# A change to a kernel

A Trainium2 kernel in raw Bass. Each change is traced through the code before it is run; then its result is given, and at the end why.

## The inputs

From the reference program:

~~~python
kernel_name = 'mk_decoder_postln_d1_seqx_r8_4ce92a'
~~~

The reference program's inputs, by name, type and shape:

~~~text
x: float32 [16, 64, 256]
ctx_512: float32 [16, 64, 64]
L0_attn_slope_rate: float32 [16, 1, 1]
L0_attn_w_qkv: float32 [256, 6144]
L0_attn_w_gate: float32 [256, 2048]
L0_attn_w_out: float32 [2048, 256]
L0_attn_rms_weight: float32 [2048]
L0_xattn_Wc: float32 [256, 256]
L0_xattn_bc: float32 [256]
L0_ffn_Wg: float32 [8, 256]
L0_ffn_w1: float32 [8, 704, 256]
L0_ffn_w3: float32 [8, 704, 256]
L0_ffn_w2: float32 [8, 256, 704]
~~~

## The kernel

This version passes the check below. Parts that the changes do not touch are left out, as marked.

~~~python
from contextlib import ExitStack
import concourse.bass as bass
import concourse.mybir as mybir
from concourse.alu_op_type import AluOpType as ALU
ACT = mybir.ActivationFunctionType
F32 = mybir.dt.float32
F32R = mybir.dt.float32r
I32 = mybir.dt.int32
U32 = mybir.dt.uint32
AX_X = mybir.AxisListType.X
P = 128
BATCHES, SEQ, HID = 16, 64, 256
T = BATCHES * SEQ
KT = HID // P
TT = T // P
H, D = 16, 128
HALF = 512
TH = HALF // P
PAIRS = H // 2
STEPS = 2 * H
GROUPS, HD = 4, 16
XH = GROUPS * 4
CTX = GROUPS * HD
VW = 2 * HD + 2
ROWS = 32
NR = P // ROWS
E, INTER = 8, 704
ITILES = -(-INTER // P)
HB = INTER // 2
SLOTS = 3
# ... lines 31 to 36 stand in the diff
TABLE = MAX_TILES + 2
EPS_RMS = 1e-6
EPS_LN = 1e-5
def decoder_layer(nc, d):
    with ExitStack() as ctx:
        def sb(name, shape, dt=F32):
            return ctx.enter_context(nc.sbuf_tensor(name, shape, dt))
        def psum(name):
            return ctx.enter_context(nc.psum_tensor(name, [P, 512], F32))
        def sem(name):
            return ctx.enter_context(nc.semaphore(name))
        acc = sb("acc", [P, TT, HID])
# ... lines 49 to 52 left out
        before = sb("before", [P, P])
        mhalf = sb("mhalf", [P, TT])
        eps_ln = sb("eps_ln", [P, 1])
        off1 = sb("off1", [P, TT])
        off2 = sb("off2", [P, TT])
# ... lines 58 to 64 stand in the diff
            wf_h.append(split_sb(f"wf_h{i}", F32R))
            wf_l.append(split_sb(f"wf_l{i}", F32R))
        splits.close()
        x1T = [sb(f"x1T_{i}", [P, KT, P]) for i in range(2)]
        prob = [sb(f"prob{i}", [P, XH, SEQ]) for i in range(2)]
        probT = [sb(f"probT{i}", [P, 4, P]) for i in range(2)]
        xoT = sb("xoT", [P, KT, P])
        x2T = sb("x2T", [P, KT, P])
        z2 = [sb(f"z2_{i}", [P, HID]) for i in range(2)]
        xo = sb("xo", [P, HID])
        x2 = sb("x2", [P, TT, HID])
        k_all = sb("k_all", [P, BATCHES, 2, P])
        v_all = sb("v_all", [P, BATCHES, GROUPS, VW])
        wc = sb("wc", [P, KT, HID])
        wg = sb("wg", [P, KT, E])
        bc = sb("bc", [P, HID])
        st1 = sb("st1", [P, TT, 6])
        mv1 = sb("mv1", [P, TT, 2])
        rs1 = sb("rs1", [P, TT])
        st2 = sb("st2", [P, TT, 6])
        mv2 = sb("mv2", [P, TT, 2])
        rs2 = sb("rs2", [P, TT])
        pmax = sb("pmax", [P, XH])
        prec = sb("prec", [P, XH])
        ms = sb("ms", [P, TT])
        zero = sb("zero", [P, HID])
        numbers = sb("numbers", [P, TABLE])
        base = sb("base", [P, E])
        best = sb("best", [P, TT, E])
        best_at = sb("best_at", [P, TT, E], U32)
        chosen = sb("chosen", [P, TT, 2])
# ... lines 96 to 101 stand in the diff
        lower = sb("lower", [P, TT])
        upper = sb("upper", [P, TT])
        ratio = sb("ratio", [P, TT])
# ... lines 105 to 109 left out
        tiles_of = sb("tiles_of", [P, E])
# ... lines 111 to 124 left out
        free_at = sb("free_at", [P, E], I32)
        seen = sb("seen", [P, 3])
        steps = sb("steps", [P, 2], I32)
# ... lines 128 to 137 stand in the diff
        ctx_rows = early("ctx_rows", [P, BATCHES, CTX])
        x_raw = early("x_raw", [P, KT, T])
        xh = early("xh", [P, KT, T], F32R)
        xl = early("xl", [P, KT, T], F32R)
        wa_raw = [early(f"w{a}_raw", [P, KT, 3, D]) for a in range(2)]
        wv_raw = early("wv_raw", [P, KT, 2, D])
# ... lines 144 to 161 left out
        o_sq = [early(f"o_sq{i}", [P, HALF]) for i in range(2)]
        sq_acc = early("sq_acc", [P, T])
# ... lines 164 to 171 left out
        y_rows = [sb(f"y_rows{i}", [P, HID]) for i in range(2)]
# ... lines 173 to 180 left out
        ps_s, ps_o, ps_y0, ps_y1 = (psum(n) for n in ("ps_s", "ps_o", "ps_y0", "ps_y1"))
# ... lines 182 to 196 left out
        s_zero = sem("sums_zeroed")
        s_hi = sem("hi_made")
        s_wasp = [sem(f"w{a}_split") for a in range(2)]
        s_wvsp = sem("wv_split")
        s_wosp = sem("wo_split")
        s_pq, s_pk, s_pg, s_pv = sem("q_projected"), sem("k_projected"), sem("g_projected"), sem("v_projected")
        s_q, s_k, s_g, s_v = sem("q_ready"), sem("k_ready"), sem("g_ready"), sem("v_ready")
        s_s, s_p, s_o, s_go, s_sq = sem("scores_done"), sem("p_ready"), sem("o_done"), sem("go_ready"), sem("o_squared")
        s_sqa = sem("squares_added")
# ... lines 206 to 211 left out
        s_zt, s_xz, s_rc = sem("zero_tile"), sem("x_sorted_zeroed"), sem("routing_constants")
        s_xr, s_yz = sem("x_rows_loaded"), sem("y_sorted_zeroed")
        s_kz, s_vz = sem("k_zeroed"), sem("v_zeroed")
        s_kl, s_cl, s_wl = sem("k_loaded"), sem("ctx_loaded"), sem("cross_weights_loaded")
        s_va = sem("v_arranged")
# ... lines 217 to 230 left out
        s_slots, s_scat, s_ordered = sem("slots_ready"), sem("rows_scattered"), sem("slots_ordered")
# ... lines 232 to 235 left out
        s_ew = sem("expert_weights_loaded")
        s_wf = [sem(f"chunk_loaded{i}") for i in range(2)]
        s_wfh, s_wfl = sem("chunk_high_made"), sem("chunk_low_made")
        s_sth, s_stl = [[sem(f"chunk_{n}_stored{i}") for i in range(2)] for n in ("high", "low")]
# ... lines 240 to 248 left out
        s_yst = [sem(f"y_stored{i}") for i in range(2)]
# ... lines 250 to 279 left out
        def one(t, i):
            return t[0:1, i:i + 1] if isinstance(i, int) else t[0:1, bass.ds(i, 1)]
        @block.sync
        def _(sp):
            def load_wa(i, a):
                sp.dma_start(wa_raw[a][:, :, :, :], d["wa"][2 * i + a]).then_inc(s_wa[a], 16)
            def load_wv(i):
# ... lines 287 to 328 stand in the diff
                             ).then_inc(s_x[c], 16)
                if c == 0:
                    load_wa(0, 0)
                    load_wv(0)
# ... lines 333 to 382 stand in the diff
            for e in range(SLOTS):
                load_expert(e)
            sp.wait_ge(s_tab, 1)
            for e in range(SLOTS, E):
                free = sp.value_load(free_at[0:1, e - SLOTS:e - SLOTS + 1], min_val=1, max_val=MAX_TILES + 1)
                sp.wait_ge(s_yd, free)
                load_expert(e)
            for t0, t1 in ((0, TT // 2), (TT // 2, TT - 2), (TT - 2, TT)):
                sp.wait_ge(s_x3, t1)
                sp.dma_start(d["out"].rearrange("(t p) n -> p t n", p=P)[:, t0:t1, :],
                             acc[:, t0:t1, :]).then_inc(s_out, 16)
            sp.wait_ge(s_out, 48)
        @block.scalar
        def _(act):
            act.dma_start(slope[:, :], d["slope"].to_broadcast([P, H])).then_inc(s_slope, 16)
# ... lines 398 to 411 left out
            def high(s):
                a, c = s // 2, s % 2
                nc.scalar.activation(go_h[a][:, c * HALF:(c + 1) * HALF], go[s % 2][:, :], ACT.Copy).then_inc(s_gh, 1)
            def step(it, s, first):
                n = 4 * it + s
                par = s % 2
                act.wait_ge(s_pq, n + 1)
                if not (first and s < 2):
                    act.wait_ge(s_s, n - 1)
                nc.scalar.activation(qT[par][:, :], ps_q[:, :], ACT.Silu).then_inc(s_q, 1)
                if s < 2:
                    values(4 * it + 2 * s, s, 0, not first, it)
                act.wait_ge(s_pk, n + 1)
                nc.scalar.activation(kT[par][:, :], ps_k[:, :], ACT.Silu).then_inc(s_k, 1)
                if s < 2:
                    values(4 * it + 2 * s + 1, s, 1, False, it)
                if not (first and s == 0):
                    act.wait_ge(s_go, n)
                    if not (first and s < 3):
                        act.wait_ge(s_sqa, n - 2)
                    nc.scalar.activation(o_sq[1 - par][:, :], ps_o[:, :], ACT.Square).then_inc(s_sq, 1)
# ... lines 433 to 445 stand in the diff
                rows = slice(hh * SEQ, (hh + 1) * SEQ)
# ... lines 447 to 459 stand in the diff
                ins = nc.scalar.activation(heads, heads, ACT.Exp)
                if f == 1:
                    ins.then_inc(s_pe, 1)
# ... lines 463 to 468 left out
            for p in CROSS_STEPS:
# ... lines 470 to 492 left out
                if has(p + 3):
# ... lines 494 to 496 left out
                    nc.scalar.activation(x1T[(p + 3) % 2][:, :, :].rearrange("p k t -> p (k t)"),
                                         ps_o[:, 0:HID], ACT.Copy, scale=HD ** -0.5).then_inc(s_x1T, 1)
                if has(p - 1):
                    act.wait_ge(s_x2t, p)
                    if p >= 2:
# ... lines 502 to 508 stand in the diff
            def row_at(i):
                return act.value_load(one(row, i), min_val=0, max_val=E * T - P)
            first_rows = [row_at(i) for i in range(2)]
# ... lines 512 to 514 left out
            act.wait_ge(s_dif, 1)
            nc.scalar.activation(ratio[:, :], ratio[:, :], ACT.Exp).then_inc(s_rexp, 1)
            def expert_stage(i, par, h, t, y):
# ... lines 518 to 525 stand in the diff
                if h:
                    for c in range(2):
                        act.wait_ge(s_h[c], i + 1)
# ... lines 529 to 532 left out
                if t:
                    act.wait_ge(s_tt, i + 2)
                    if later(i, 1):
                        act.wait_ge(s_h[1], i)
                    nc.scalar.activation(xt_h[nxt][:, :, :].rearrange("p k t -> p (k t)"), ps_x1[:, 0:HID], ACT.Copy
# ... lines 538 to 544 stand in the diff
                        act.wait_ge(s_yd, i)
                    nc.scalar.activation(hidT_h[par][:, 0:4, :].rearrange("p k t -> p (k t)"), ps_s[:, :], ACT.Copy
                                         ).then_inc(s_hTh[0], 1)
                    nc.scalar.activation(hidT_h[par][:, 4:6, :].rearrange("p k t -> p (k t)"), ps_o[:, 0:2 * P],
# ... lines 549 to 551 left out
        def _(pool):
# ... lines 553 to 556 left out
            nc.gpsimd.affine_select(out=visible[:, :], in_=visible[:, :], compare_op=ALU.is_ge, fill=0.0,
                                    base=0, pattern=[[1, P]], channel_multiplier=-1).then_inc(s_vis, 1)
            pool.wait_ge(s_vis, 2)
            nc.gpsimd.memset(visible[0:SEQ, SEQ:P], 0.0).then_inc(s_vis, 1)
            pool.wait_ge(s_dist, 1)
            pool.wait_ge(s_vis, 3)
            nc.gpsimd.tensor_tensor(dist[:, :], dist[:, :], visible[:, :], ALU.mult).then_inc(s_dist, 1)
            nc.gpsimd.memset(zero[:, :], 0.0).then_inc(s_zt, 1)
# ... lines 565 to 574 left out
            nc.gpsimd.memset(eps_ln[:, :], EPS_LN).then_inc(s_const, 1)
            pool.wait_ge(s_cm, 2)
            nc.gpsimd.affine_select(out=ident[:, :], in_=ident[:, :], compare_op=ALU.not_equal, fill=1.0,
# ... lines 578 to 601 stand in the diff
                    pool.wait_ge(eps_ready, count)
                nc.gpsimd.tensor_tensor(out, var, mhalf[:, 0:out.shape[1]], ALU.pow).then_inc(done, 1)
            pool.wait_ge(s_const, 4)
            pool.wait_ge(s_ms, 1)
            for ts in (slice(0, 1), slice(1, TT)):
                inv_root(rms_r[:, ts], ms[:, ts], None, s_rms, 1, None)
            pool.wait_ge(s_wl, 48)
            def scatter(q):
                pool.wait_ge(s_pos, 2 * q + 2)
# ... lines 611 to 617 stand in the diff
                        in_=x2[:, q, :], in_offset=None).then_inc(s_scat, 16)
            def root_and_offset(q, mv, rs, off, eps_and_root, done):
                inv_root(rs[:, q:q + 1], mv[:, q, 1:2], eps_and_root, eps_and_root, 2 * q + 1, eps_ln[:, :])
                pool.wait_ge(eps_and_root, 2 * q + 2)
                nc.gpsimd.tensor_scalar(off[:, q:q + 1], mv[:, q, 0:1], rs[:, q:q + 1], -1.0, ALU.mult, ALU.mult
                                        ).then_inc(done, 1)
            for p in CROSS_STEPS:
                if has(p + 3):
                    q = p + 3
                    pool.wait_ge(s_x1, q + 1)
                    nc.gpsimd.tensor_tensor(acc[:, q, :], x_rows[:, q, :], bc[:, :], ALU.add).then_inc(s_x1b, 1)
# ... lines 629 to 642 left out
            def stored(counts, nth):
                n = [pool.value_load(counts[0:1, par:par + 1], min_val=0, max_val=16 * MAX_TILES)
                     for par in range(2)]
                for par in range(2):
                    pool.wait_ge(s_yst[par], n[par])
                nc.gpsimd.tensor_tensor(seen[:, nth - 1:nth], ones[:, 0:1], ones[:, 0:1], ALU.add).then_inc(s_seen, 1)
                pool.wait_ge(s_seen, nth)
            pool.wait_ge(s_tab, 1)
            nc.gpsimd.tensor_tensor(seen[:, 0:1], ones[:, 0:1], ones[:, 0:1], ALU.add).then_inc(s_seen, 1)
            pool.wait_ge(s_ordered, 1)
# ... lines 653 to 659 left out
            for half in range(2):
                ts = slice(half * TT // 2, (half + 1) * TT // 2)
                pool.wait_ge(s_c4, (half + 1) * TT // 2)
                inv_root(rs3[:, ts], mv3[:, ts, 1], s_e3, s_r3, half + 1, eps_ln[:, :].to_broadcast([P, TT // 2]))
        @block.vector
        def _(dve):
# ... lines 666 to 694 left out
            nc.vector.tensor_tensor(wv_l[:, :, :], wv_raw[:, :, :, :].rearrange("p k a e -> p k (a e)"),
                                    wv_h[:, :, :], ALU.subtract).then_inc(s_wvsp, 1)
            split_x(1, 2)
            dve.wait_ge(s_exp, 1)
            nc.vector.tensor_tensor(decay[:, :, :], decay[:, :, :],
                                    visible[:, None, :].to_broadcast([P, H, P]), ALU.mult).then_inc(s_decay, 1)
            dve.wait_ge(s_small, 16)
            nc.vector.tensor_scalar(rms_w[:, :], rms_w[:, :], 0.5, None, ALU.mult).then_inc(s_half, 1)
            dve.wait_ge(s_half, 1)
            def mask(m, s, it_of, early):
# ... lines 705 to 712 left out
                nc.vector.tensor_tensor(pT[s % 2][:, :].rearrange("p (j i) -> p j i", j=TH),
                                        ps_s[:, :].rearrange("p (j i) -> p j i", j=TH),
                                        head.to_broadcast([P, TH, P]), ALU.mult).then_inc(s_p, 1)
            def gate(m, s):
                dve.wait_ge(s_o, m + 1)
                dve.wait_ge(s_g, m + 1)
                nc.vector.scalar_tensor_tensor(out=go[s % 2][:, :], in0=tg[s % 2][:, :],
                                               scalar=1.0, in1=ps_o[:, :], op0=ALU.add, op1=ALU.mult
                                               ).then_inc(s_go, 1)
            def low(m, s):
# ... lines 723 to 725 left out
                nc.vector.tensor_tensor(go_l[a][:, toks], go[s % 2][:, :], go_h[a][:, toks],
                                        ALU.subtract).then_inc(s_gl, 1)
            def add_out(i, c):
                for b in range(2):
                    dve.wait_ge(s_y[b], 2 * i + c + 1)
                    part = acc[:, TH * c + 2 * b:TH * c + 2 * b + 2, :].rearrange("p t n -> p (t n)")
                    nc.vector.tensor_tensor(part, part, ps_y[b][:, :], ALU.add).then_inc(s_ya[b], 1)
            def step(it, s, first):
                n = 4 * it + s
                last_it = it - 1 if s == 0 else it
                if not (first and s == 0):
                    mask(n - 1, (s - 1) % 4, last_it, first and s < 3)
                    if not (first and s == 1):
                        low(n - 2, (s - 2) % 4)
                if s == 0:
                    if not first:
                        dve.wait_ge(s_pg, n)
                    split_a(it, 1, 3 * it + 3)
                if not (first and s == 0):
                    if not first and s in (1, 2):
# ... lines 746 to 757 stand in the diff
                for a in range(2):
                    r = rms_w[:, 2 * it + a:2 * it + a + 1] if isinstance(it, int) \
                        else rms_w[:, bass.ds(2 * it + a, 1)]
                    nc.vector.tensor_scalar(wo_h[:, a, :], wo_raw[:, a, :], r, None, ALU.mult).then_inc(s_woh, 1)
                for a in range(2):
                    r = rms_w[:, 2 * it + a:2 * it + a + 1] if isinstance(it, int) \
                        else rms_w[:, bass.ds(2 * it + a, 1)]
                    dve.wait_ge(s_woh, 2 * it + a + 1)
                    ins = nc.vector.scalar_tensor_tensor(out=wo_l[:, a, :], in0=wo_raw[:, a, :], scalar=r,
                                                         in1=wo_h[:, a, :], op0=ALU.mult, op1=ALU.subtract)
                ins.then_inc(s_wosp, 1)
# ... lines 769 to 776 stand in the diff
                            split_a(it + 1, 0, 3 * it + 4)
# ... lines 778 to 809 stand in the diff
                    dve.wait_ge(s_pvx, p + 1)
                    got = ps_x[:, 0:XH // 2 * VW].rearrange("p (j c) -> p j c", c=VW)
# ... lines 812 to 819 stand in the diff
                    if p >= 1:
                        dve.wait_ge(s_xot, p)
                    tt(xo[:, :].rearrange("p (j h d) -> p j h d", h=2, d=HD),
                       got[:, :, 0:2 * HD].rearrange("p j (h d) -> p j h d", h=2),
                       prec[:, :].rearrange("p (j h) -> p j h", h=2)[:, :, :, None]
                       .to_broadcast([P, XH // 2, 2, HD]), ALU.mult).then_inc(s_xo, 1)
                if has(p - 3):
                    q = p - 3
                    dve.wait_ge(s_cnt, q + 1)
                    for k in range(2):
                        nc.vector.tensor_tensor_reduce(out=pos_of[:, q, k, :], in0=ps_x1[:, E:2 * E],
                                                       in1=pick[:, q, k, :], scale=1.0, scalar=0.0, op0=ALU.mult,
                                                       op1=ALU.add, accum_out=slot_f[:, q, k:k + 1]).then_inc(s_pos, 1)
                if has(p + 2):
# ... lines 834 to 843 left out
                    for f in range(2):
                        tt(prob[q % 2][:, 8 * f:8 * f + 8, :].rearrange("p (r h) t -> p r h t", r=NR),
                           sc_all[:, :, f * P:(f + 1) * P].rearrange("p r (h t) -> p r h t", h=2),
                           pmax[:, :].rearrange("p (r f h) -> p r f h", r=NR, f=2)[:, :, f, :, None]
                           .to_broadcast([P, NR, 2, SEQ]), ALU.subtract).then_inc(s_sub, 1)
                if has(p + 4):
# ... lines 850 to 852 left out
                    nc.vector.scalar_tensor_tensor(out=acc[:, q, :], in0=acc[:, q, :], scalar=rms_r[:, q:q + 1],
                                                   in1=x_rows[:, q, :], op0=ALU.mult, op1=ALU.add).then_inc(s_z1, 1)
                    dve.wait_ge(s_z1, q + 1)
                    nc.vector.bn_stats(st1[:, q, :], acc[:, q, :]).then_inc(s_b1, 1)
                    dve.wait_ge(s_b1, q + 1)
                    nc.vector.bn_aggr(mv1[:, q, :], st1[:, q, :]).then_inc(s_m1, 1)
                if has(p - 2):
                    q = p - 2
                    dve.wait_ge(s_rt, q + 1)
                    nc.vector.max(best[:, q, :], ps_x1[:, 0:E]).then_inc(s_sort, 1)
                    dve.wait_ge(s_sort, q + 1)
                    nc.vector.max_index(best_at[:, q, :], best[:, q, :], ps_x1[:, 0:E]).then_inc(s_at, 1)
                    dve.wait_ge(s_at, q + 1)
                    tt(pick[:, q, :, :], numbers[:, None, 0:E].to_broadcast([P, 2, E]),
                       best_at[:, q, 0:2, None].to_broadcast([P, 2, E]), ALU.is_equal).then_inc(s_pk2, 1)
                    dve.wait_ge(s_pk2, q + 1)
                    tt(sofar[:, q + 1, :, :], sofar[:, q, :, :], pick[:, q, :, :], ALU.add).then_inc(s_both, 1)
                if has(p):
# ... lines 871 to 876 left out
                    nc.vector.bn_stats(st2[:, p, :], z2[p % 2][:, :]).then_inc(s_b2, 1)
                    dve.wait_ge(s_b2, p + 1)
                    nc.vector.bn_aggr(mv2[:, p, :], st2[:, p, :]).then_inc(s_m2, 1)
            made = [0]
            def table_step(ins):
                made[0] += 1
                ins.then_inc(s_r, 1)
                dve.wait_ge(s_r, made[0])
# ... lines 885 to 898 left out
            end = src
# ... lines 900 to 912 left out
            ts1(steps[:, 1:2], parity_f[:, :], 1.0, None, ALU.add).then_inc(s_row, 1)
# ... lines 914 to 922 left out
            ts1(stores_lo[:, 0:1], pairs_f[:, 1:2], 16.0, None, ALU.mult)
            tt(w_part[:, 0, 0:1], end[:, E - 2:E - 1], pairs_f[:, 1:2], ALU.subtract)
            table_step(tt(w_part[:, 1, 0:1], end[:, E - 1:E], pairs_f[:, 0:1], ALU.subtract))
            ts1(stores_lo[:, 1:2], w_part[:, 0, 0:1], 16.0, None, ALU.mult)
            ts1(stores_all[:, 0:1], pairs_f[:, 0:1], 16.0, None, ALU.mult)
# ... lines 928 to 933 stand in the diff
            def weight_step(ins):
                steps_w[0] += 1
                ins.then_inc(s_w, 1)
                dve.wait_ge(s_w, steps_w[0])
            tt(ratio[:, :], best[:, :, 1], best[:, :, 0], ALU.subtract).then_inc(s_dif, 1)
# ... lines 939 to 954 left out
            def expert_stage(i, par, h, t, y):
                if h:
                    for c in range(2):
# ... lines 958 to 960 left out
                        tt(hid[:, c * HB:(c + 1) * HB], act_h[:, c * HB:(c + 1) * HB],
                           sc_all[:, 2 * c + 1, 0:HB], ALU.mult).then_inc(s_hm[c], 1)
                if t:
                    dve.wait_ge(s_tH, i + 2)
                    tt(xt_l[1 - par][:, :, :].rearrange("p k t -> p (k t)"), ps_x1[:, 0:HID],
                       xt_h[1 - par][:, :, :].rearrange("p k t -> p (k t)"), ALU.subtract).then_inc(s_tT, 1)
                if y:
                    dve.wait_ge(s_yd, i + 1)
                    if later(i, 3):
                        dve.wait_ge(s_yst[1 - par], 8 * (i - 1) if par else 8 * (i - 2))
                    nc.vector.tensor_copy(y_rows[1 - par][:, :], ps_x[:, 0:HID]).then_inc(s_yr, 1)
                if h:
                    for b, (bank, ks) in enumerate(((ps_s, slice(0, 4)), (ps_o, slice(4, 6)))):
                        dve.wait_ge(s_hTh[b], i + 1)
                        tt(hidT_l[par][:, ks, :].rearrange("p k t -> p (k t)"), bank[:, 0:(ks.stop - ks.start) * P],
                           hidT_h[par][:, ks, :].rearrange("p k t -> p (k t)"), ALU.subtract).then_inc(s_hT[b], 1)
            expert_steps(dve, expert_stage)
            for t in range(TT):
                dve.wait_ge(s_ga[t], 16)
                nc.vector.scalar_tensor_tensor(out=acc[:, t, :], in0=y_got[0][:, t, :], scalar=weight[0][:, t:t + 1],
                                               in1=x2[:, t, :], op0=ALU.mult, op1=ALU.add).then_inc(s_c1, 1)
            for t in range(TT):
                dve.wait_ge(s_ga[t], 32)
                dve.wait_ge(s_c1, t + 1)
                nc.vector.scalar_tensor_tensor(out=acc[:, t, :], in0=y_got[1][:, t, :], scalar=weight[1][:, t:t + 1],
                                               in1=acc[:, t, :], op0=ALU.mult, op1=ALU.add).then_inc(s_c2, 1)
# ... lines 987 to 996 left out
        def _(pe):
# ... lines 998 to 1018 left out
            def values(n_v, c, part):
# ... lines 1020 to 1022 left out
                for j in range(2):
                    t0 = c * HALF + (2 * part + j) * P
# ... lines 1025 to 1050 left out
            def out_product(i, c):
                pe.wait_ge(s_gl, 4 * i + 3 + c)
                pe.wait_ge(s_wosp, i + 1)
                for b in range(2):
                    if not (isinstance(i, int) and i == 0 and c == 0):
                        pe.wait_ge(s_ya[b], 2 * i + c)
                    for t in range(2):
                        t0 = (TH * c + 2 * b + t) * P
# ... lines 1059 to 1064 left out
            def step(it, s, first):
                n = 4 * it + s
                a, c = s // 2, s % 2
                lag, lag_s, lag_it = n - 1, (s - 1) % 4, (it - 1 if s == 0 else it)
                started = not (first and s == 0)
                if c == 0 and started:
                    pe.wait_ge(s_wasp[a], it + 1)
                if started:
                    pe.wait_ge(s_q, n)
                project(ps_q, a, 0, c, s_pq, not started)
                if s == 0:
                    pe.wait_ge(s_wvsp, it + 1)
                if s < 2:
                    values(4 * it + 2 * s, c, 0)
                if started:
                    scores(lag, 1 - s % 2)
                    pe.wait_ge(s_k, n)
                project(ps_k, a, 1, c, s_pk)
                if s < 2:
                    values(4 * it + 2 * s + 1, c, 1)
                if started:
                    attend(lag, lag_s, lag_it)
                    pe.wait_ge(s_g, n)
                project(ps_g, a, 2, c, s_pg)
                if s < 2 and not first:
                    out_product(it - 1, s)
# ... lines 1091 to 1102 left out
            pe.wait_ge(s_wl, 48)
            pe.wait_ge(s_const, 4)
            keep_busy(6, ps_q[:, 0:HID], ones[:, :], wc[:, 0, :])
            pe.wait_ge(s_sqa, STEPS)
# ... lines 1107 to 1110 left out
            pe.wait_ge(s_sq, STEPS)
            pe.wait_ge(s_ya[0], 2 * PAIRS)
            keep_busy(4, ps_s[:, 0:HID], ones[:, :], wc[:, 0, :])
            def turn(bank, src, done, n=KT):
                for k in range(n):
                    ins = nc.tensor.transpose(bank[:, k * P:(k + 1) * P], src(k), ident[:, :])
                ins.then_inc(done, 1)
            for p in CROSS_STEPS:
                if p < 0:
                    if p == CROSS_STEPS[0]:
                        pe.wait_ge(s_ya[1], 2 * PAIRS)
                    keep_busy(3, ps_x[:, 0:HID], ones[:, :], wc[:, 0, :])
# ... lines 1123 to 1128 stand in the diff
                        f, r = j // NR, j % NR
                        for b in range(2):
                            ins = mm(ps_x[b * SEQ:(b + 1) * SEQ, j * VW:(j + 1) * VW],
                                     probT[f][:, r, b * SEQ:(b + 1) * SEQ],
                                     v_all[:, 2 * p + b, 2 * f + r // 2, :], start=True, stop=True)
                    ins.then_inc(s_pvx, 1)
                if has(p + 2):
# ... lines 1136 to 1141 left out
                    for f in range(2):
                        for b in range(2):
                            for r in range(NR):
                                rows = slice(r * ROWS, (r + 1) * ROWS)
                                cols = slice(b * SEQ, (b + 1) * SEQ)
# ... lines 1147 to 1217 left out
            def expert_stage(i, par, h, t, y):
                nxt = 1 - par
# ... lines 1220 to 1234 left out
                if t:
                    pe.wait_ge(s_xt[nxt], 8 * (i + 3) if par else 8 * (i + 2))
# ... lines 1237 to 1265 left out
def kernel(**inputs):
# ... lines 1267 to 1274 left out
    arrays = {
# ... lines 1276 to 1281 left out
        "ctxT": f["ctx_512"].reshape(T, CTX).T,
        "wcT": f["L0_xattn_Wc"].T,
        "bc": f["L0_xattn_bc"].reshape(1, HID),
        "wgT": f["L0_ffn_Wg"].T,
        "wf": np.concatenate([
# ... lines 1287 to 1296 stand in the diff
        a = np.ascontiguousarray(a)
        sent[f"in_{name}"] = a
        d[name] = nc.dram_tensor(f"in_{name}", a.shape, mybir.dt.from_np(a.dtype), kind="ExternalInput").ap()
    d["out"] = nc.dram_tensor("out_x", (T, HID), F32, kind="ExternalOutput").ap()
# ... lines 1301 to 1303 left out
~~~

## The check

Each version is built for the chip and then run in the instruction-level simulator with its race detector on. The run must end, and the outputs must be finite and agree with the reference within bounds. A version can fail by a data race, a semaphore race, a deadlock, NaN or inf, wrong values, a read of memory that it has not written, or a refusal by the build. The simulator fills memory that was never written with NaN and refuses most reads of bytes that still belong to an earlier tile.

## Change 1, to the kernel above

~~~diff
--- before.py
+++ after.py
@@ -31,6 +31,9 @@
 W13 = KT * 2 * INTER
 WF = W13 + ITILES * HID
 PART = WF // 4
+SKEW = 2
+CHUNKS = STEPS - SKEW
+CHUNK = 1162
 HPAD = ITILES * P
 MIN_TILES = 2 * T // P
 MAX_TILES = MIN_TILES + E - 1
@@ -58,7 +61,7 @@
         x_rows = sb("x_rows", [P, TT, HID])
         splits = ExitStack()
         def split_sb(name, dt=F32):
-            return splits.enter_context(nc.sbuf_tensor(name, [P, PART], dt))
+            return splits.enter_context(nc.sbuf_tensor(name, [P, CHUNK], dt))
         wf_raw = [split_sb(f"wf_raw{i}") for i in range(2)]
         wf_h, wf_l = [], []
         for i in range(2):
@@ -96,6 +99,8 @@
         pick = sb("pick", [P, TT, 2, E])
         sofar = sb("sofar", [P, TT + 1, 2, E])
         slot_f = sb("slot_f", [P, TT, 2])
+        far = sb("far", [P, E])
+        hop_of = sb("hop_of", [P, TT, 2])
         pos_of = sb("pos_of", [P, TT, 2, E])
         slot_of = sb("slot_of", [P, TT, 2], U32)
         slot = [sb(f"slot{i}", [P, TT], U32) for i in range(2)]
@@ -128,10 +133,10 @@
         stores_lo = sb("stores_lo", [P, 2], I32)
         stores_all = sb("stores_all", [P, 2], I32)
         x_sorted = nc.dram_tensor("x_sorted", (E * T, HID), F32, kind="Internal").ap()
-        y_sorted = nc.dram_tensor("y_sorted", (E * T, HID), F32, kind="Internal").ap()
+        y_sorted = nc.dram_tensor("y_sorted", ((MAX_TILES + 1) * P, HID), F32, kind="Internal").ap()
         rms_r = sb("rms_r", [P, TT])
-        wf_hi = nc.dram_tensor("wf_hi", (E, P, WF), F32, kind="Internal").ap()
-        wf_lo = nc.dram_tensor("wf_lo", (E, P, WF), F32, kind="Internal").ap()
+        wf_hi = nc.dram_tensor("wf_hi", (P, CHUNKS * CHUNK), F32, kind="Internal").ap()
+        wf_lo = nc.dram_tensor("wf_lo", (P, CHUNKS * CHUNK), F32, kind="Internal").ap()
         region = ExitStack()
         def early(name, shape, dt=F32):
             return region.enter_context(nc.sbuf_tensor(name, shape, dt))
@@ -287,42 +292,77 @@
                 sp.dma_start(wv_raw[:, :, :, :], d["wv"][i]).then_inc(s_wv, 16)
             def load_wo(i):
                 sp.dma_start(wo_raw[:, :, :], d["wo"][i]).then_inc(s_wo, 16)
-            def load_chunk(i, s):
-                sp.dma_start(wf_raw[s % 2][:, :], d["wf"][i][:, s * PART:(s + 1) * PART]).then_inc(s_wf[s % 2], 16)
-            def store_chunk(i, s):
-                cols = slice(s * PART, (s + 1) * PART)
-                sp.wait_ge(s_wfh, 4 * i + s + 1)
-                sp.dma_start(wf_hi[i][:, cols], wf_h[s % 2][:, :].bitcast(F32)).then_inc(s_sth[s % 2], 16)
-                sp.wait_ge(s_wfl, 4 * i + s + 1)
-                sp.dma_start(wf_lo[i][:, cols], wf_l[s % 2][:, :].bitcast(F32)).then_inc(s_stl[s % 2], 16)
-            def fill(rows, done, i):
-                share = rows.rearrange("(c p t) n -> c p t n", c=PAIRS, p=P)
+            def load_chunk(c):
+                sp.dma_start(wf_raw[c % 2][:, :], d["wf"][:, c * CHUNK:(c + 1) * CHUNK]).then_inc(s_wf[c % 2], 16)
+            def store_high(c):
+                sp.wait_ge(s_wfh, c + 1)
+                sp.dma_start(wf_hi[:, c * CHUNK:(c + 1) * CHUNK], wf_h[c % 2][:, :].bitcast(F32)
+                             ).then_inc(s_sth[c % 2], 16)
+            def store_low(c):
+                sp.wait_ge(s_wfl, c + 1)
+                sp.dma_start(wf_lo[:, c * CHUNK:(c + 1) * CHUNK], wf_l[c % 2][:, :].bitcast(F32)
+                             ).then_inc(s_stl[c % 2], 16)
+            def fill_x(i):
+                share = x_sorted.rearrange("(c p t) n -> c p t n", c=PAIRS, p=P)
                 sp.dma_start(share[i, :, :, :],
-                             zero[:, None, :].to_broadcast([P, E * TT // PAIRS, HID])).then_inc(done, 16)
-            def pair_loads(i, next1, next2):
-                store_chunk(i, 0)
-                load_chunk(i, 2)
-                if next1:
+                             zero[:, None, :].to_broadcast([P, E * TT // PAIRS, HID])).then_inc(s_xz, 16)
+            def fill_y(t0, t1):
+                sp.dma_start(y_sorted.rearrange("(t p) n -> p t n", p=P)[:, t0:t1, :],
+                             zero[:, None, :].to_broadcast([P, t1 - t0, HID])).then_inc(s_yz, 16)
+            def cross_loads(n):
+                if n == 6:
+                    sp.dma_start(k_all[:, :, :, :].rearrange("p b f n -> p b (f n)"),
+                                 zero[:, None, :].to_broadcast([P, BATCHES, 2 * P])).then_inc(s_kz, 16)
+                    v_flat = v_all[:, :, :, :].rearrange("p b g n -> p (b g n)")
+                    sp.dma_start(v_flat.rearrange("p (c n) -> p c n", n=P),
+                                 zero[:, None, 0:P].to_broadcast([P, BATCHES * GROUPS * VW // P, P])
+                                 ).then_inc(s_vz, 16)
+                if n == 7:
+                    for hh in range(2):
+                        sp.dma_start(ctx_rows[hh * SEQ:(hh + 1) * SEQ, :, :],
+                                     d["ctx"].rearrange("(b t) d -> t b d", t=SEQ)).then_inc(s_cl, 16)
+                if 8 <= n < 16:
+                    r, hh = (n - 8) // 2, n % 2
+                    if n == 8:
+                        sp.wait_ge(s_kz, 16)
+                    for f in range(2):
+                        p0, g = r * ROWS + hh * HD, 2 * f + r // 2
+                        sp.dma_start(k_all[p0:p0 + HD, :, f, hh * SEQ:(hh + 1) * SEQ],
+                                     d["ctxT"][g * HD:(g + 1) * HD, :].rearrange("d (b t) -> d b t", t=SEQ)
+                                     ).then_inc(s_kl, 16)
+                if n == 16:
+                    sp.dma_start(x_rows[:, :, :], d["x"].rearrange("(t p) n -> p t n", p=P)).then_inc(s_xr, 16)
+                if n == 17:
+                    sp.dma_start(wc[:, :, :], d["wcT"].rearrange("(k p) n -> p k n", p=P)).then_inc(s_wl, 16)
+                    sp.dma_start(wg[:, :, :], d["wgT"].rearrange("(k p) n -> p k n", p=P)).then_inc(s_wl, 16)
+                    sp.dma_start(bc[:, :], d["bc"].to_broadcast([P, HID])).then_inc(s_wl, 16)
+            def step_loads(n):
+                i, s, c = n // 4, n % 4, n - SKEW
+                if s == 0:
+                    if i >= 1:
+                        sp.wait_ge(s_wosp, i)
+                        load_wo(i)
+                    if i + 1 < PAIRS:
+                        sp.wait_ge(s_wvsp, i + 1)
+                        load_wv(i + 1)
+                if s == 1 and i + 1 < PAIRS:
                     sp.wait_ge(s_wasp[1], i + 1)
                     load_wa(i + 1, 1)
-                fill(x_sorted, s_xz, i)
-                store_chunk(i, 1)
-                load_chunk(i, 3)
-                store_chunk(i, 2)
-                if next1:
-                    load_chunk(i + 1, 0)
-                if next2:
+                if s == 3 and i + 2 < PAIRS:
                     sp.wait_ge(s_wasp[0], i + 2)
                     load_wa(i + 2, 0)
-                    sp.wait_ge(s_wvsp, i + 2)
-                    load_wv(i + 2)
-                if next1:
-                    sp.wait_ge(s_wosp, i + 1)
-                    load_wo(i + 1)
-                fill(y_sorted, s_yz, i)
-                store_chunk(i, 3)
-                if next1:
-                    load_chunk(i + 1, 1)
+                if c >= 1:
+                    store_low(c - 1)
+                    if c + 1 < CHUNKS:
+                        load_chunk(c + 1)
+                cross_loads(n)
+                if n >= 16 and n % 2 == 0:
+                    fill_x((n - 16) // 2)
+                if n in (19, 23, 27):
+                    t0 = 2 * (n - 19)
+                    fill_y(t0, t0 + 8)
+                if c >= 0:
+                    store_high(c)
             for c in range(2):
                 sp.dma_start(x_raw[:, :, c * HALF:(c + 1) * HALF],
                              d["xT"].rearrange("(k p) t -> p k t", p=P)[:, :, c * HALF:(c + 1) * HALF]
@@ -333,50 +373,25 @@
                     load_wo(0)
                     load_wa(0, 1)
             sp.dma_start(rms_w[:, :], d["rms"]).then_inc(s_small, 16)
-            for hh in range(2):
-                sp.dma_start(ctx_rows[hh * SEQ:(hh + 1) * SEQ, :, :],
-                             d["ctx"].rearrange("(b t) d -> t b d", t=SEQ)).then_inc(s_cl, 16)
-            sp.wait_ge(s_zt, 1)
-            sp.dma_start(sq_acc[:, :].rearrange("p (c n) -> p c n", n=HID),
-                         zero[:, None, :].to_broadcast([P, T // HID, HID])).then_inc(s_zero, 16)
-            sp.dma_start(acc[:, :, :], zero[:, None, :].to_broadcast([P, TT, HID])).then_inc(s_zero, 16)
-            sp.dma_start(k_all[:, :, :, :].rearrange("p b f n -> p b (f n)"),
-                         zero[:, None, :].to_broadcast([P, BATCHES, 2 * P])).then_inc(s_kz, 16)
-            v_flat = v_all[:, :, :, :].rearrange("p b g n -> p (b g n)")
-            sp.dma_start(v_flat.rearrange("p (c n) -> p c n", n=P),
-                         zero[:, None, 0:P].to_broadcast([P, BATCHES * GROUPS * VW // P, P])).then_inc(s_vz, 16)
-            load_chunk(0, 0)
-            load_chunk(0, 1)
             sp.wait_ge(s_wasp[0], 1)
             load_wa(1, 0)
-            sp.wait_ge(s_wvsp, 1)
-            load_wv(1)
-            sp.dma_start(x_rows[:, :, :], d["x"].rearrange("(t p) n -> p t n", p=P)).then_inc(s_xr, 16)
-            sp.wait_ge(s_kz, 16)
-            for r in range(NR):
-                for hh in range(2):
-                    for f in range(2):
-                        p0, g = r * ROWS + hh * HD, 2 * f + r // 2
-                        sp.dma_start(k_all[p0:p0 + HD, :, f, hh * SEQ:(hh + 1) * SEQ],
-                                     d["ctxT"][g * HD:(g + 1) * HD, :].rearrange("d (b t) -> d b t", t=SEQ)
-                                     ).then_inc(s_kl, 16)
-            sp.dma_start(wc[:, :, :], d["wcT"].rearrange("(k p) n -> p k n", p=P)).then_inc(s_wl, 16)
-            sp.dma_start(wg[:, :, :], d["wgT"].rearrange("(k p) n -> p k n", p=P)).then_inc(s_wl, 16)
-            sp.dma_start(bc[:, :], d["bc"].to_broadcast([P, HID])).then_inc(s_wl, 16)
-            pair_loads(0, True, True)
-            with sp.Fori(1, PAIRS - 2) as i:
-                pair_loads(i, True, True)
-            pair_loads(PAIRS - 2, True, False)
-            pair_loads(PAIRS - 1, False, False)
+            load_chunk(0)
+            sp.wait_ge(s_zt, 1)
+            sp.dma_start(acc[:, :, :], zero[:, None, :].to_broadcast([P, TT, HID])).then_inc(s_zero, 16)
+            load_chunk(1)
+            for n in range(STEPS):
+                step_loads(n)
+            store_low(CHUNKS - 1)
             def load_expert(e):
                 for w, of in ((w_h, wf_hi), (w_l, wf_lo)):
                     for c in range(4):
                         cols = slice(c * PART, (c + 1) * PART)
-                        sp.dma_start(w[:, e % SLOTS, cols].bitcast(F32), of[e][:, cols]).then_inc(s_ew, 16)
+                        sp.dma_start(w[:, e % SLOTS, cols].bitcast(F32),
+                                     of[:, e * WF + c * PART:e * WF + (c + 1) * PART]).then_inc(s_ew, 16)
                 sp.wait_ge(s_ew, 128 * (e + 1))
             for b in range(2):
-                sp.wait_ge(s_sth[b], 16 * 2 * E)
-                sp.wait_ge(s_stl[b], 16 * 2 * E)
+                sp.wait_ge(s_sth[b], 16 * (CHUNKS // 2))
+                sp.wait_ge(s_stl[b], 16 * (CHUNKS // 2))
             sp.wait_ge(s_pms, 1)
             for b in range(2):
                 sp.wait_ge(s_y[b], 2 * PAIRS)
@@ -433,13 +448,23 @@
                     high((s - 1) % 4)
                 act.wait_ge(s_pg, n + 1)
                 nc.scalar.activation(tg[par][:, :], ps_g[:, :], ACT.Tanh, scale=0.5).then_inc(s_g, 1)
-                act.wait_ge(s_wf[par], 16 * (2 * it + s // 2 + 1))
-                if not (first and s < 2):
-                    act.wait_ge(s_sth[par], 16 * (2 * it + s // 2))
-                    act.wait_ge(s_wfl, n - 1)
+                if first and s < SKEW:
+                    return
+                done = 2 * it + (s - SKEW) // 2
+                act.wait_ge(s_wf[par], 16 * (done + 1))
+                if not first:
+                    act.wait_ge(s_sth[par], 16 * done)
+                    act.wait_ge(s_wfl, n - SKEW - 1)
                 nc.scalar.activation(wf_h[par][:, :], wf_raw[par][:, :], ACT.Copy).then_inc(s_wfh, 1)
             for s in range(4):
                 step(0, s, True)
+            with act.Fori(1, PAIRS) as it:
+                for s in range(4):
+                    step(it, s, False)
+            act.wait_ge(s_go, STEPS)
+            act.wait_ge(s_sqa, STEPS - 2)
+            nc.scalar.activation(o_sq[(STEPS - 1) % 2][:, :], ps_o[:, :], ACT.Square).then_inc(s_sq, 1)
+            high(3)
             act.wait_ge(s_vz, 18)
             act.wait_ge(s_cl, 32)
             for hh in range(2):
@@ -447,13 +472,6 @@
                 nc.scalar.activation(v_all[rows, :, :, hh * HD:(hh + 1) * HD],
                                      ctx_rows[rows, :, :].rearrange("p b (g d) -> p b g d", g=GROUPS),
                                      ACT.Copy).then_inc(s_va, 1)
-            with act.Fori(1, PAIRS) as it:
-                for s in range(4):
-                    step(it, s, False)
-            act.wait_ge(s_go, STEPS)
-            act.wait_ge(s_sqa, STEPS - 2)
-            nc.scalar.activation(o_sq[(STEPS - 1) % 2][:, :], ps_o[:, :], ACT.Square).then_inc(s_sq, 1)
-            high(3)
             def exponentials(q, f):
                 act.wait_ge(s_sub, 2 * q + f + 1)
                 heads = prob[q % 2][:, f * XH // 2:(f + 1) * XH // 2, :]
@@ -502,7 +520,7 @@
                         act.wait_ge(s_rt, p - 1)
                     nc.scalar.activation(x2T[:, :, :].rearrange("p k t -> p (k t)"),
                                          ps_s[:, 0:HID], ACT.Copy).then_inc(s_x2T, 1)
-            act.wait_ge(s_yz, 16 * PAIRS)
+            act.wait_ge(s_yz, 48)
             act.wait_ge(s_row, 1)
             def load_tile(r, par):
                 act.dma_start(xt_rows[par][:, :], x_sorted[bass.ds(r, P), :]).then_inc(s_xt[par], 16)
@@ -518,8 +536,6 @@
                 nxt = 1 - par
                 if h and t:
                     r = row_at(i + 2)
-                if y:
-                    r_y = row_at(i - 1)
                 if h and t:
                     act.wait_ge(s_tt, i + 1)
                     load_tile(r, par)
@@ -538,7 +554,7 @@
                                          ).then_inc(s_tH, 1)
                 if y:
                     act.wait_ge(s_yr, i)
-                    act.dma_start(y_sorted[bass.ds(r_y, P), :], y_rows[nxt][:, :]).then_inc(s_yst[nxt], 16)
+                    act.dma_start(y_sorted[bass.ds((i - 1) * P, P), :], y_rows[nxt][:, :]).then_inc(s_yst[nxt], 16)
                 if h:
                     act.wait_ge(s_ht, i + 1)
                     if later(i, 2):
@@ -578,24 +594,25 @@
                                     base=0, pattern=[[-1, P]], channel_multiplier=1).then_inc(s_const, 1)
             nc.gpsimd.affine_select(out=before[:, :], in_=ones[:, :], compare_op=ALU.is_gt, fill=0.0,
                                     base=0, pattern=[[1, P]], channel_multiplier=-1).then_inc(s_const, 1)
-            pool.wait_ge(s_vz, 16)
-            for hh in range(2):
-                nc.gpsimd.memset(v_all[hh * SEQ:(hh + 1) * SEQ, :, :, 2 * HD + hh:2 * HD + hh + 1], 1.0
-                                 ).then_inc(s_vz, 1)
-                pool.wait_ge(s_vz, 17 + hh)
-            pool.wait_ge(s_zero, 32)
             def add_squares(n, s):
                 c = s % 2
                 half = sq_acc[:, c * HALF:(c + 1) * HALF]
                 pool.wait_ge(s_sq, n + 1)
-                if not isinstance(n, int) or n >= 2:
-                    pool.wait_ge(s_sqa, n - 1)
+                if isinstance(n, int) and n < 2:
+                    nc.gpsimd.tensor_copy(half, o_sq[s % 2][:, :]).then_inc(s_sqa, 1)
+                    return
+                pool.wait_ge(s_sqa, n - 1)
                 nc.gpsimd.tensor_tensor(half, half, o_sq[s % 2][:, :], ALU.add).then_inc(s_sqa, 1)
             for s in range(4):
                 add_squares(s, s)
             with pool.Fori(1, PAIRS) as it:
                 for s in range(4):
                     add_squares(4 * it + s, s)
+            pool.wait_ge(s_vz, 16)
+            for hh in range(2):
+                nc.gpsimd.memset(v_all[hh * SEQ:(hh + 1) * SEQ, :, :, 2 * HD + hh:2 * HD + hh + 1], 1.0
+                                 ).then_inc(s_vz, 1)
+                pool.wait_ge(s_vz, 17 + hh)
             def inv_root(out, var, eps_ready, done, count, eps):
                 if eps is not None:
                     nc.gpsimd.tensor_tensor(var, var, eps, ALU.add).then_inc(eps_ready, 1)
@@ -611,7 +628,7 @@
                 nc.gpsimd.tensor_copy(slot_of[:, q, :], slot_f[:, q, :]).then_inc(s_slots, 1)
                 pool.wait_ge(s_slots, q + 1)
                 if q == 0:
-                    pool.wait_ge(s_xz, 128)
+                    pool.wait_ge(s_xz, 16 * PAIRS)
                 for k in range(2):
                     pool.indirect_dma_start(
                         out=x_sorted, out_offset=bass.IndirectOffsetOnAxis(ap=slot_of[:, q, k:k + 1], axis=0),
@@ -746,12 +763,16 @@
                         dve.wait_ge(s_y[1], 2 * it - 1 + s - 1)
                     gate(n - 1, (s - 1) % 4)
                 if s < 2 and not first:
+                    if isinstance(it, int) and it == 1 and s == 0:
+                        dve.wait_ge(s_zero, 16)
                     add_out(it - 1, s)
-            def chunk_low(s, it, early):
-                dve.wait_ge(s_wfh, 4 * it + s + 1)
-                if not early:
-                    dve.wait_ge(s_stl[s % 2], 16 * (2 * it + s // 2))
-                nc.vector.tensor_tensor(wf_l[s % 2][:, :], wf_raw[s % 2][:, :], wf_h[s % 2][:, :],
+            def chunk_low(it, s):
+                c, back = 4 * it + s - SKEW - 1, (s - SKEW - 1) // 2
+                par = (s - SKEW - 1) % 2
+                dve.wait_ge(s_wfh, c + 1)
+                if not isinstance(c, int) or c >= 2:
+                    dve.wait_ge(s_stl[par], 16 * (2 * it + back))
+                nc.vector.tensor_tensor(wf_l[par][:, :], wf_raw[par][:, :], wf_h[par][:, :],
                                         ALU.subtract).then_inc(s_wfl, 1)
             def scale_out(it):
                 dve.wait_ge(s_wo, 16 * it + 16)
@@ -769,8 +790,6 @@
             def pair(it, first, last):
                 for s in range(4):
                     step(it, s, first)
-                    if s == 0 and first:
-                        dve.wait_ge(s_zero, 32)
                     if s == 2:
                         if not last:
                             dve.wait_ge(s_pg, 4 * it + 2)
@@ -778,32 +797,32 @@
                     if s == 3 and not last:
                         dve.wait_ge(s_pv, 4 * it + 4)
                         split_v(it + 1, 3 * it + 5)
-                    if not (first and s == 0):
-                        chunk_low((s - 1) % 4, it - 1 if s == 0 else it, first and s < 3)
+                    if not (first and s <= SKEW):
+                        chunk_low(it, s)
                     if s == 3:
                         scale_out(it)
             pair(0, True, False)
-            with dve.Fori(1, PAIRS - 1) as it:
+            pair(1, False, False)
+            with dve.Fori(2, PAIRS - 1) as it:
                 pair(it, False, False)
             pair(PAIRS - 1, False, True)
             mask(STEPS - 1, 3, PAIRS - 1, False)
             low(STEPS - 2, 2)
             gate(STEPS - 1, 3)
             low(STEPS - 1, 3)
-            chunk_low(3, PAIRS - 1, False)
+            chunk_low(PAIRS, 0)
             add_out(PAIRS - 1, 0)
             dve.wait_ge(s_pms, 1)
             nc.vector.tensor_scalar(ms[:, :], ps_q[:, 0:TT], 1.0 / (H * D), EPS_RMS, ALU.mult, ALU.add
                                     ).then_inc(s_ms, 1)
             add_out(PAIRS - 1, 1)
             dve.wait_ge(s_xr, 16)
-            dve.wait_ge(s_va, 2)
             dve.wait_ge(s_kl, 16 * 16)
             dve.wait_ge(s_rms, 1)
             for b in range(2):
                 dve.wait_ge(s_ya[b], 2 * PAIRS)
-            dve.wait_ge(s_sth[0], 16 * 2 * E)
-            dve.wait_ge(s_stl[0], 16 * 2 * E)
+            dve.wait_ge(s_sth[0], 16 * (CHUNKS // 2))
+            dve.wait_ge(s_stl[0], 16 * (CHUNKS // 2))
             tt, tred = nc.vector.tensor_tensor, nc.vector.tensor_reduce
             for p in CROSS_STEPS:
                 if has(p):
@@ -812,8 +831,8 @@
                     if p >= 1:
                         dve.wait_ge(s_xo, p)
                     else:
-                        dve.wait_ge(s_sth[1], 16 * 2 * E)
-                        dve.wait_ge(s_stl[1], 16 * 2 * E)
+                        dve.wait_ge(s_sth[1], 16 * (CHUNKS // 2))
+                        dve.wait_ge(s_stl[1], 16 * (CHUNKS // 2))
                     nc.vector.reciprocal(prec[:, :].rearrange("p (j h) -> p j h", h=2), got[:, :, 2 * HD:VW]
                                          ).then_inc(s_pr, 1)
                     dve.wait_ge(s_pr, p + 1)
@@ -928,6 +947,13 @@
             ts1(stores_all[:, 1:2], w_part[:, 1, 0:1], 16.0, None, ALU.mult)
             ts1(free_at[:, :], end[:, :], 1.0, None, ALU.add).then_inc(s_tab, 1)
             dve.wait_ge(s_pos, 2 * TT)
+            table_step(tt(far[:, :], end[:, :], tiles_of[:, :], ALU.subtract))
+            table_step(nc.vector.scalar_tensor_tensor(out=far[:, :], in0=far[:, :], scalar=float(P), in1=base[:, :],
+                                                      op0=ALU.mult, op1=ALU.subtract))
+            table_step(tt(pos_of[:, :, :, :], pick[:, :, :, :],
+                          far[:, None, None, :].to_broadcast([P, TT, 2, E]), ALU.mult))
+            table_step(tred(hop_of[:, :, :], pos_of[:, :, :, :], AX_X, ALU.add))
+            table_step(tt(slot_f[:, :, :], slot_f[:, :, :], hop_of[:, :, :], ALU.add))
             tt(slot[0][:, :], slot_f[:, :, 0], slot_f[:, :, 1], ALU.min)
             tt(slot[1][:, :], slot_f[:, :, 0], slot_f[:, :, 1], ALU.max).then_inc(s_ordered, 1)
             steps_w = [0]
@@ -1123,6 +1149,8 @@
                 if has(p):
                     if p >= 1:
                         pe.wait_ge(s_z2, p)
+                    else:
+                        pe.wait_ge(s_va, 2)
                     for b in range(2):
                         pe.wait_ge(s_pT[b], p + 1)
                     for j in range(XH // 2):
@@ -1287,10 +1315,12 @@
             np.stack([f["L0_ffn_w1"], f["L0_ffn_w3"]], 1).reshape(E, 2 * INTER, KT, P).transpose(0, 3, 2, 1)
             .reshape(E, P, W13),
             np.pad(f["L0_ffn_w2"].transpose(0, 2, 1), ((0, 0), (0, HPAD - INTER), (0, 0)))
-            .reshape(E, ITILES, P, HID).transpose(0, 2, 1, 3).reshape(E, P, ITILES * HID)], axis=2),
+            .reshape(E, ITILES, P, HID).transpose(0, 2, 1, 3).reshape(E, P, ITILES * HID)], axis=2)
+        .transpose(1, 0, 2).reshape(P, E * WF),
         "rms": f["L0_attn_rms_weight"].reshape(H, D).T,
         "slope": f["L0_attn_slope_rate"].reshape(1, H),
     }
+    arrays["wf"] = np.pad(arrays["wf"], ((0, 0), (0, CHUNKS * CHUNK - E * WF)))
     nc = bacc.Bacc("TRN2", target_bir_lowering=False, num_devices=1)
     d, sent = {}, {}
     for name, a in arrays.items():
~~~

### Trace

1. Hunks in order.
   - Constants SKEW=2, CHUNKS=30, CHUNK=1162 are added.
   - The six split buffers go from PART to CHUNK columns.
   - `far` and `hop_of` are new.
   - `y_sorted` becomes (MAX_TILES+1)*P rows. `wf_hi` and `wf_lo` become (P, CHUNKS*CHUNK).
   - The SP helpers are rewritten: per-step loads, with the k_all/v_all zeroing at n=6, ctx at 7, k loads at 8..15, x_rows at 16, weights at 17, `fill_x` from 16 and `fill_y` from 19. The old prologue versions are removed.
   - `load_expert` reads flat columns, and the final counts use CHUNKS//2.
   - ACT: the high half of a chunk is skewed by two steps, the v_all arrangement moves after the loop, the s_yz threshold becomes 48, and the y store goes to tile i-1.
   - Pool: the ones in v_all come after the squares, the first squares are copied, and the s_xz constant is respelled.
   - DVE: the `s_zero` wait moves, `chunk_low` is skewed, pair 1 is peeled, the `s_va` wait leaves DVE, and slots are re-based.
   - PE: an `s_va` wait is added.
   - Host: `wf` is transposed and padded.

2. Chunk arithmetic. W13 = 2*2*704 = 2816, WF = 2816 + 6*256 = 4352, PART = 1088. E*WF = 34816 and 30*1162 = 34860, so the pad is 44 columns. The host pad `CHUNKS * CHUNK - E * WF` matches. Expert e reads columns e*4352 up to at most 34816, which is in range.

3. ACT high counts. `done = 2 * it + (s - SKEW) // 2`. At it=0, s=2: done=0 and s_wf[0]>=16. At it=1, s=0: n=4, chunk 2, done=1, s_wf[0]>=32, s_sth[0]>=16, s_wfl>=1. Chunk 0's high has then been stored and its low made. At it=7, s=3: chunk 29, done=14, s_wf[1]>=240. There are fifteen loads per parity, so the counts agree.

4. DVE low counts. At it=0, s=3: c=0, par 0, no s_stl wait. At it=1, s=0: c=1, par=(-3)%2=1, and the int test skips the wait. At it=1, s=1: c=2, s_stl[0]>=16*(2-1)=16. At it=3, s=3: c=12, s_stl[0]>=96, six stores for chunks 0..10. The tail `chunk_low(PAIRS, 0)` gives c=29, s_stl[1]>=16*14. These agree too.

5. Does SP deadlock against them? At step n, `store_low(c-1)` waits s_wfl>=c, produced by DVE in step n. `store_high(c)` waits on ACT in step n. `load_chunk(c+1)` was issued one step ahead of its use. `load_wo(i)` waits s_wosp>=i, from `scale_out` of the previous pair. `load_wa(i+1, 1)` at s=1 waits on `split_a(it, 1, ...)`, done by DVE at s=0. `load_wa(i + 2, 0)` at s=3 follows the split at s=2. Nothing in SP's queue waits for something SP issues later, so no cycle appears.

6. The larger split buffers: what lies under them? `splits.close()` frees the six before `x1T` is allocated, so the names after it take the same addresses. Allocation order is wf_raw0, wf_raw1, wf_h0, wf_l0, wf_h1, wf_l1. Bytes per partition from the base of `splits`: before, 6*4352 = 26112. After, each is 1162*4 = 4648, six are 27888, and wf_l1 spans 23240..27888 (padding would only push it further).

   The names allocated afterwards:
   - x1T: 2*1024, to 2048
   - prob: 2*4096, to 10240
   - probT: 2*2048, to 14336
   - xoT: to 15360
   - x2T: to 16384
   - z2: 2*1024, to 18432
   - xo: to 19456
   - x2: 8*256*4 = 8192, to 27648
   - k_all: 27648 to 44032

   Formerly the split region ended inside x2, 1536 bytes short of k_all. Now wf_l1 runs at least 240 bytes into k_all. The overlap takes in wf_l1 columns 1102..1161 and k_all's batch 0, f=0, columns 0..59, on all 128 partitions.

7. Does anything keep k_all idle while wf_l1 lives? No: the DVE waits on s_sth and s_stl before CROSS_STEPS protect only the engine-written aliases. k_all is written by DMA in the loop. At n=6, c=4: SP runs `store_low(3)`, which issues `sp.dma_start(wf_lo[...], wf_l[c % 2][:, :].bitcast(F32))` reading wf_l1, then `load_chunk(5)`, then `cross_loads(6)`, which issues the zero DMA into `k_all[:, :, :, :]`. Between the two there is no wait on s_stl[1]. The Trainium skill's DMA page says two DMAs through one engine or queue are not ordered and only the completion semaphore orders them. So the zero write and the store's read of bytes 27648..27888 are unordered.

8. The same bytes later. DVE's low for chunk 5 (n=8, it=2, s=0) writes wf_l1 after s_stl[1]>=32, with no wait on s_kz, so it is unordered with the zero DMA. At n=8, the k load for r=0, hh=0 `k_all[p0:p0 + HD, :, f, hh * SEQ:(hh + 1) * SEQ]` with f=0 writes columns 0..63, while chunk 5's low write and store use the tail. Chunks 7..29 then overwrite those key columns with low residues, and the key loads are not repeated. Even with a lucky order, batch 0's keys for f=0 would be wrong in at least 60 columns, and the stored lows of some chunks may be damaged.

9. Could the tail columns be unused? The DVE write and the DMA read both take `wf_l[...][:, :]` in full, so all 1162 columns are touched. The 44 pad columns exist only in chunk 29.

10. Remaining places. sq_acc's first touch is now `tensor_copy` for n=0 and 1, one per half, legal in SBUF on Pool, and n=2 waits s_sqa>=1. acc's zero is waited for by DVE before pair 1's first `add_out`. MAX_TILES = 16+7 = 23, so y_sorted has 24 tiles: fills at t0 = 0, 8 and 16 cover it, and s_yz reaches 48. fill_x runs at n=16,18..30, eight shares, s_xz 128. v_all is read by PE after s_va 2. ACT waits s_vz>=18, which needs the zero DMA's 16 and Pool's two increments.

11. Slot re-basing: `far` = (end - tiles_of)*128 - base, masked by pick and summed into hop_of, then added to slot_f, each step waited by `table_step`. Pool's scatter copied slot_f into slot_of, read by DMA. The increments of s_pos and the later `s_ordered` do not by themselves show Pool's copies finished before slot_f is rewritten. Lines left out may cover this, and it matters less than step 7.

12. Weighing. The overlap of wf_l1 with k_all is fixed by the sizes, and the unordered pair at n=6 is met on every run, well before output. Wrong keys would follow. Forecast: the race detector reports the k_all zeroing against the low-half store or write of wf_l1, a data race.

Verdict before the run: it fails with a data race (chance of passing: 6 in 100).

### Result

The version failed with a data race.

~~~text
RaceCondition: Single-core race (core 0)
WRITE(wf_l1) without proper synchronization with prior op WRITE(k_all) that updates k_zeroed to 16, but this WRITE only waited on k_zeroed >= 0. The prior op is SDMA packets on HWDGE queue of SP (qSPDynamicHW) engines 0,1,2,3,4,5,6,7,8,9,10,11,12,13,14,15 (#29 on engine 0).
Prior Instruction I-97 :  SP DMACopy out=[dt.float32@k_all_set:[[4096, 128], [256, 16], [1, 256]]] in=[dt.float32@zero_set:[[256, 128], [0, 16], [1, 256]]] queue=qSPDynamicHW mode=Copy oob_is_err=True cce_op=AluOpType.bypass single_packet=False ant_dge_precooked=False  update:S[k_zeroed]+=16
Current Instruction I-1737 : DVE TensorTensor wait:S[chunk_low_stored1]>=R[DVE_tmp_1734] out=[dt.float32r@wf_l1_set:[[1162, 128], [1, 1162]]] in=[dt.float32@wf_raw1_set:[[1162, 128], [1, 1162]], dt.float32r@wf_h1_set:[[1162, 128], [1, 1162]]] op=AluOpType.subtract  update:S[chunk_low_made]++1
~~~

## Trying a fix

Steps 6 to 8 found this: the DVE write of wf_l1 (I-1737) waited on k_zeroed >= 0, not the 16 of k_all's zero DMA (I-97). Late-written pick and pos_of must fill the overlap instead. Step 11's slot_f rewrite likewise needs Pool's eight copies awaited.

~~~diff
--- before.py
+++ after.py
@@ -77,4 +77,6 @@
         xo = sb("xo", [P, HID])
         x2 = sb("x2", [P, TT, HID])
+        pick = sb("pick", [P, TT, 2, E])
+        pos_of = sb("pos_of", [P, TT, 2, E])
         k_all = sb("k_all", [P, BATCHES, 2, P])
         v_all = sb("v_all", [P, BATCHES, GROUPS, VW])
@@ -97,10 +99,8 @@
         best_at = sb("best_at", [P, TT, E], U32)
         chosen = sb("chosen", [P, TT, 2])
-        pick = sb("pick", [P, TT, 2, E])
         sofar = sb("sofar", [P, TT + 1, 2, E])
         slot_f = sb("slot_f", [P, TT, 2])
         far = sb("far", [P, E])
         hop_of = sb("hop_of", [P, TT, 2])
-        pos_of = sb("pos_of", [P, TT, 2, E])
         slot_of = sb("slot_of", [P, TT, 2], U32)
         slot = [sb(f"slot{i}", [P, TT], U32) for i in range(2)]
@@ -948,4 +948,5 @@
             ts1(free_at[:, :], end[:, :], 1.0, None, ALU.add).then_inc(s_tab, 1)
             dve.wait_ge(s_pos, 2 * TT)
+            dve.wait_ge(s_slots, TT)
             table_step(tt(far[:, :], end[:, :], tiles_of[:, :], ALU.subtract))
             table_step(nc.vector.scalar_tensor_tensor(out=far[:, :], in0=far[:, :], scalar=float(P), in1=base[:, :],
~~~

The two moved tiles add 1024 bytes, so k_all starts at 28672, beyond 27888. DVE first writes them at p=2 and p=3, after its p=0 waits on both odd-chunk stores, and total space is unchanged. The s_slots wait asks for eight copies that need only earlier DVE work. A left-out early write of pick, or another fault hidden so far, remains the risk; a pass is likelier than not. Chance of passing: 80 in 100.

The patched version passed the check.

The pass confirms that `k_all` no longer lies under `wf_l1`; the patched version was not run on a chip. The patch cures the fault by layout and gives up no part of the change. Without padding `pick` alone covers the 240 bytes; `pos_of` is spare room. No run tested the `s_slots` wait alone, so its need is not proven. The claim that the eight copies need only earlier DVE work is too narrow: in the printed `scatter` Pool waits on `s_xz` when q is 0, so the later copies also stand behind SP's fills of `x_sorted`, and the calls of `scatter` are left out. SP's fills wait for nothing that DVE does after the new wait, so they close no cycle.

## Why change 1 failed

The deciding rule is in the message: overlapping writes need an order between them, here by a wait on the first one's semaphore or on something that comes after it. Before the change the split buffers, 1088 columns each, ended at 26112, inside `x2`, and that kept them off `k_all`.

A chip would be harmed: by the code, later odd chunks' lows overwrite key columns that are not loaded again.

The trace in hindsight. Step 8's "Chunks 7..29" is too wide: only the odd chunks write `wf_l1`, and the even ones write `wf_l0`. Step 6 decided it, and the overlap it found holds, and so does step 8 apart from that range. Step 7, and step 12 where it repeats it, goes too far in calling the store's read and the later zeroing unordered: within one ring a later packet's write comes after an earlier packet's read, and across engines nothing is ordered. The printed text does not show that the overlapping bytes lie on different engines in the two DMAs, and the message does not report this pair. The base-relative sum assumed that no padding intervenes; the message confirms the overlap. Step 11 left a doubt on left-out lines: DVE rewrote `slot_f` after waiting for `s_pos`, which does not cover Pool's copy into `slot_of`. The patched version waits for `s_slots` there; whether the rewrite would have been reported without that wait was not run.

To carry over. When buffers in a region that is closed and reused grow, add up in bytes which later names now lie under them, and check that every DMA or engine write of each newly overlapped name is ordered after the old buffer's last use, by its own wait or through an earlier one.
